# A change to a kernel

A Trainium2 kernel in raw Bass. Each change is traced through the code before it is run; then its result is given, and at the end why.

## The inputs

The reference program's inputs, by name, type and shape:

~~~text
L0_attn_x: float32 [8, 512, 128]
L0_attn_mask: int32 [4, 256]
L0_attn_Wq: float32 [128, 128]
L0_attn_bq: float32 [128]
L0_attn_Wk: float32 [128, 128]
L0_attn_bk: float32 [128]
L0_attn_Wv: float32 [128, 128]
L0_attn_bv: float32 [128]
L0_attn_Wo: float32 [128, 128]
L0_attn_bo: float32 [128]
L0_ffn_sim_matrix: float32 [128, 16]
L0_ffn_gates: float32 [16]
L0_ffn_q_proj: float32 [16, 128, 64]
L0_ffn_k_proj: float32 [16, 128, 64]
L0_ffn_v_proj: float32 [16, 128, 64]
L0_ffn_o_proj: float32 [16, 64, 128]
~~~

## The kernel

This version passes the check below. Parts that the changes do not touch are left out, as marked.

~~~python
from contextlib import ExitStack
import concourse.bass as bass
from concourse import mybir
F32 = mybir.dt.float32
F16 = mybir.dt.float16
BF16 = mybir.dt.bfloat16
ALU = mybir.AluOpType
ACT = mybir.ActivationFunctionType
AX = mybir.AxisListType
P = 128
BIG = 1.0e30
LN_EPS = 1e-5
NORM_EPS = 1e-12
DEN_EPS = 1e-6
def due(count):
    return not isinstance(count, int) or count > 0
class Chain:
    def __init__(self, engine, semaphore, per_pass, index):
        self.engine, self.semaphore, self.n = engine, semaphore, 0
        self.per_pass, self.index = per_pass, index
    def step(self, instruction):
        self.n += 1
        instruction.then_inc(self.semaphore, 1)
        self.engine.wait_ge(self.semaphore, self.index * self.per_pass + self.n)
    def end(self):
        assert self.n == self.per_pass, self.n
def build(nc, x_in, wq_in, bq_in, wk_in, bk_in, wv_in, bv_in, wo_in, bo_in,
          sim_in, gates_in, eq_in, ek_in, ev_in, eo_in, out):
    B, T, D = x_in.shape
    E, _, HD = eq_in.shape
    NT = T // P
    C = 32
    CT = P // C
    NC = T // C
    H, M = 16, 8
    G = 4
    S4 = H // G
    M1 = M + 1
# ... lines 39 to 44 stand in the diff
    ND = NC // DB
    SCALE = float(HD) ** -0.5
    assert D == P and H * M == D and NC == 16 and ND * DB == NC - 1
    ctx = ExitStack()
    with ctx:
        def sb(name, shape, dt=F32):
            return ctx.enter_context(nc.sbuf_tensor(name, shape, dt))
        def sem(name):
            return ctx.enter_context(nc.semaphore(name))
        ident = sb("ident", [P, P])
        ident_bf = sb("ident_bf", [P, P], BF16)
        ones = sb("ones", [P, P])
        future_bf = sb("future_bf", [P, P], BF16)
        past = sb("past", [P, C])
        place_mask = sb("place_mask", [P, S4])
        block_mask = sb("block_mask", [P, VW])
        pair_sel = sb("pair_sel", [P, PAIRS, 2, HD], BF16)
        rank = sb("rank", [P, E])
        half = sb("half", [P, NT])
        neg_half = sb("neg_half", [P, NT])
        half16 = sb("half16", [P, E])
        stage = sb("stage", [P, E, W3])
        w3_hi = sb("w3_hi", [P, E, W3], F16)
        w3_lo = sb("w3_lo", [P, E, W3], F16)
        lin_w = sb("lin_w", [P, 3, D])
        lin_hi = sb("lin_hi", [P, 3, D], F16)
        lin_lo = sb("lin_lo", [P, 3, D], F16)
        wv_raw = sb("wv_raw", [P, D])
        bv_raw = sb("bv_raw", [P, D])
        bv_row = sb("bv_row", [P, D])
# ... lines 75 to 77 left out
        eo = sb("eo", [P, PAIRS, D])
        sim = sb("sim", [P, E])
        sim_sq = sb("sim_sq", [P, E])
        sim_r = sb("sim_r", [P, 4, E])
        sim_hi = sb("sim_hi", [P, E], F16)
        sim_lo = sb("sim_lo", [P, E], F16)
        gates = sb("gates", [P, E])
        sig = sb("sig", [P, 3, E])
        sigmoid = sb("sigmoid", [P, E])
# ... lines 87 to 96 left out
        logit = sb("logit", [P, 2, NT, E])
        gmax = sb("gmax", [P, 8, NT])
        gate_sb = sb("gate_sb", [P, 11, NT, E])
        gexp = sb("gexp", [P, NT, E])
        rw = sb("rw", [P, NT, E])
        rw_prev = sb("rw_prev", [P, NT, E])
# ... lines 103 to 111 left out
        q_groups = sb("q_groups", [P, NC, G, C])
        k_places = sb("k_places", [P, NC, S4, C])
        k_chunks = sb("k_chunks", [P, CT, NT, D])
        v_ones = sb("v_ones", [P, NT, S4, G, M1])
        v_blocks = sb("v_blocks", [P, NC, S4, G, M1])
        scores = sb("scores", [P, NT, CT * G * C])
# ... lines 118 to 122 left out
        q_halves = sb("q_halves", [P, T], F16)
        k_high = sb("k_high", [P, T], F16)
        k_low = sb("k_low", [P, T], F16)
        smax = sb("smax", [P, NT])
        neg_max = sb("neg_max", [P, NT])
        ssum = sb("ssum", [P, NT])
        srec = sb("srec", [P, NT])
        probs = sb("probs", [P, NT, T])
        probs_t = sb("probs_t", [P, NT, T])
        attn_t = sb("attn_t", [P, T])
        rwo = sb("rwo", [P, 2, NT, E])
        rwo_parts = sb("rwo_parts", [P, NT, P], BF16)
        rwo_t = sb("rwo_t", [P, T], BF16)
        mixed = sb("mixed", [P, 2, T])
        x_res = sb("x_res", [P, NT, D])
        res = sb("res", [P, NT, D])
        out_sb = sb("out_sb", [P, NT, D])
        y_ps = [ctx.enter_context(nc.psum_tensor(f"y_ps{n}", [P, 2, 256], F32)) for n in range(2)]
        out_ps = ctx.enter_context(nc.psum_tensor("out_ps", [P, NT, D], F32))
        g_ps = [ctx.enter_context(nc.psum_tensor(f"g_ps{n}", [P, 512], F32)) for n in range(5)]
        next_hi, next_lo = xt_next[:, 0, :], xt_next[:, 1, :]
        xt_hi, xt_lo = xt_now[:, 0, :], xt_now[:, 1, :]
        y_view = [t[:, :, :].rearrange("p a b -> p (a b)")[:, 0:2 * W3] for t in y_ps]
        gate_loaded = sem("gate_loaded")
        experts_loaded = sem("experts_loaded")
        lin_loaded = sem("lin_loaded")
        out_w_loaded = sem("out_w_loaded")
        filled = sem("filled")
# ... lines 151 to 156 stand in the diff
        sim_ready = sem("sim_ready")
        lin_ready = sem("lin_ready")
        w3_ready = sem("w3_ready")
        sim_norm_read = sem("sim_norm_read")
        sim_root = sem("sim_root")
        gates_exp = sem("gates_exp")
        x_loaded = sem("x_loaded")
        stats_step = sem("stats_step")
        row_stats_ready = sem("row_stats_ready")
        var_ready = sem("var_ready")
        rstd_ready = sem("rstd_ready")
        norm_sq_ready = sem("norm_sq_ready")
        norm_ready = sem("norm_ready")
        xn_ready = sem("xn_ready")
        xt_ready = sem("xt_ready")
        xt_hi_ready = sem("xt_hi_ready")
        xt_lo_ready = sem("xt_lo_ready")
        xt_moved = sem("xt_moved")
        logits_ready = sem("logits_ready")
        logits_read = sem("logits_read")
        gate_step = sem("gate_step")
        gate_arg_ready = sem("gate_arg_ready")
        gate_exp_ready = sem("gate_exp_ready")
        rw_ready = sem("rw_ready")
        rw_kept = sem("rw_kept")
        y_ready = [sem("y_ready_v"), sem("y_ready_s")]
        y_added_v = sem("y_added_v")
        y_scaled_s = sem("y_scaled_s")
# ... lines 185 to 234 left out
                with engine.Fori(2, B - 1) as b:
                    body(b, True, True)
                body(B - 1, True, False)
            return run
        def x_of(b):
            return x_in[b].rearrange("(i p) d -> p i d", p=P)
        def out_of(b):
            return out[b].rearrange("(i p) d -> p i d", p=P)
        block = ctx.enter_context(nc.Block())
        @block.sync
        def _(sp):
            sp.dma_start(x[:, :, :], x_of(0)).then_inc(x_loaded, 16)
            sp.dma_start(sim[:, :], sim_in).then_inc(gate_loaded, 16)
            sp.dma_start(gates[:, :], gates_in.partition_broadcast(P)).then_inc(gate_loaded, 16)
            for n, w in enumerate((eq_in, ek_in, ev_in)):
                sp.dma_start(stage[:, :, n * HD:(n + 1) * HD],
                             w.rearrange("e c d -> c e d")).then_inc(experts_loaded, 16)
            sp.dma_start(eo[:, :, :], eo_in.rearrange("(p u) d c -> (u d) p c", u=2))\
              .then_inc(out_w_loaded, 16)
            sp.dma_start(wo[:, :], wo_in).then_inc(out_w_loaded, 16)
            sp.dma_start(bo_row[:, :], bo_in.partition_broadcast(P)).then_inc(out_w_loaded, 16)
            def body(b, attn, norm):
                if norm:
                    sp.wait_ge(xn_ready, (b + 1) * NT)
                    sp.dma_start(x[:, :, :], x_of(b + 1)).then_inc(x_loaded, 16)
                if attn:
                    if due(b - 1):
                        sp.wait_ge(res_ready, b - 1)
# ... lines 263 to 268 stand in the diff
                        sp.dma_start(v_blocks[C * s:C * s + C, j:NC:CT, s, :, :],
                                     v_ones[C * j:C * j + C, :, s, :, :]).then_inc(v_spread, 16)
                if attn:
                    if due(b):
                        sp.wait_ge(out_ready, b)
                    sp.dma_start(out_of(b - 1), out_sb[:, :, :]).then_inc(out_stored, 16)
            passes(body)(sp)
            sp.wait_ge(res_ready, B - 1)
            sp.dma_start(x_res[:, :, :], x_of(B - 1)).then_inc(xr_loaded, 16)
            sp.wait_ge(out_ready, B)
            sp.dma_start(out_of(B - 1), out_sb[:, :, :]).then_inc(out_stored, 16)
            sp.wait_ge(out_stored, 16 * B)
        @block.gpsimd
        def _(pool):
            g = nc.gpsimd
            g.memset(ident[:, :], 0.0).then_inc(filled, 1)
            g.memset(ones[:, :], 1.0)
            g.memset(half[:, :], 0.5)
            g.memset(half16[:, :], 0.5)
            g.memset(neg_half[:, :], -0.5).then_inc(filled, 1)
            pool.wait_ge(filled, 2)
            g.affine_select(out=ident[:, :], in_=ident[:, :], compare_op=ALU.not_equal,
                            fill=1.0, base=0, pattern=[[-1, P]], channel_multiplier=1)\
             .then_inc(ident_ready, 1)
            def norm_powers(n):
                pool.wait_ge(var_ready, n + 1)
                if due(n * NT):
                    pool.wait_ge(xn_ready, n * NT)
# ... lines 297 to 308 left out
            def y_add(b, first, last):
                for n in range(first, last):
                    i, p = n // PAIRS, n % PAIRS
# ... lines 312 to 314 left out
                    pool.wait_ge(y_scaled_s, (b * NT * (PAIRS // 2) + i * (PAIRS // 2) + p // 2 + 1) * 2)
# ... lines 316 to 319 left out
            def y_finish(b, i):
                pool.wait_ge(y_added_s, b * NT * ADDS + (i + 1) * ADDS)
                pool.wait_ge(y_added_v, (b * NT + i + 1) * PAIRS)
# ... lines 323 to 326 left out
                pool.wait_ge(y_summed, b * NT + i + 1)
                if due(b):
                    pool.wait_ge(attn_ready, b)
                if due(b):
                    pool.wait_ge(qk_tr_ready, b)
                odd, even = (y_sum[:, i, u, :].rearrange("p (n d) -> p n d", d=HD).unsqueeze(2)
                             .broadcast_to([P, 3, 2, HD]) for u in range(2))
                g.tensor_tensor(qkv[:, i, :, :, :], odd, even, ALU.add).then_inc(qkv_ready, 1)
            def place_k(b):
                pool.wait_ge(k_ready, b + 1)
                if due(b * NT):
                    pool.wait_ge(score_ready, b * NT)
                for s in range(2, S4):
                    g.tensor_tensor(k_places[:, :, s, :], k_t[:, :].rearrange("p (c t) -> p c t", t=C),
                                    place_mask[:, s:s + 1].unsqueeze(2).broadcast_to([P, NC, C]), ALU.mult)\
                     .then_inc(k_places_ready, 1)
            def state_add(b, first, last):
                for c in range(first, last):
                    pool.wait_ge(d_masked, b * ND + c // DB + 1)
                    if c == 0:
                        if due(b * NT):
                            pool.wait_ge(la_ready, b * NT)
                    else:
                        if due(b * (NC - 1) + c):
                            pool.wait_ge(state_ready, b * (NC - 1) + c)
                    g.tensor_tensor(state[:, c + 1, :], state[:, c, :], d_state[:, c, :], ALU.add)\
                     .then_inc(state_ready, 1)
            norm_powers(0)
# ... lines 355 to 371 stand in the diff
            for s in range(S4):
                rows = slice(C * s, C * s + C)
                consts.step(g.affine_select(out=past[rows, :], in_=past[rows, :], compare_op=ALU.is_ge,
# ... lines 375 to 388 stand in the diff
                                            pattern=[[-2, PAIRS], [-1, 2], [0, HD]],
                                            channel_multiplier=1))
            consts.end()
            g.memset(y_sum[:, 0, 0, 0:1], 0.0).then_inc(const_ready, 1)
            def body(b, attn, norm):
                place_k(b)
                y_add(b, 0, 8)
                if attn:
                    residual(b - 1)
                y_add(b, 8, 12)
                state_add(b, 0, 3)
                y_add(b, 12, 16)
                state_add(b, 3, 6)
                if norm:
                    norm_powers(b + 1)
                state_add(b, 6, 9)
                y_add(b, 16, 20)
                state_add(b, 9, 12)
                y_add(b, 20, 22)
                state_add(b, 12, 15)
                y_add(b, 22, 24)
                y_finish(b, 0)
                y_add(b, 24, 28)
                y_finish(b, 1)
                y_add(b, 28, 30)
                y_finish(b, 2)
                y_add(b, 30, 32)
                y_finish(b, 3)
# ... lines 417 to 419 left out
        def _(act):
            a_ = nc.scalar
# ... lines 422 to 426 left out
            act.dma_start(bv_raw[:, :], bv_in.partition_broadcast(P)).then_inc(lin_loaded, 16)
            act.wait_ge(gate_loaded, 16 * 2)
            a_.activation(sig[:, 0, :], gates[:, :], ACT.Exp, scale=-1.0).then_inc(gates_exp, 1)
            def xt_high(n):
# ... lines 431 to 435 left out
                a_.activation(next_hi, g_ps[4][:, :], ACT.Copy).then_inc(xt_hi_ready, 1)
            def gate_exp(n):
                act.wait_ge(gate_arg_ready, n + 1)
                a_.activation(gexp[:, :, :], gate_sb[:, 10, :, :], ACT.Exp).then_inc(gate_exp_ready, 1)
            def y_scale(b, first, last):
                for n in range(first, last):
                    i, p = n // PAIRS, n % PAIRS
# ... lines 443 to 453 left out
                    for u in range(2):
                        dst = acc_s[:, i, u, :] if p == 1 else y_tmp[:, count % TMP, u, :]
                        a_.activation(dst, y_view[1][:, u * W3:(u + 1) * W3], ACT.Copy,
                                      scale=rw[:, i, 2 * p + u:2 * p + u + 1]).then_inc(y_scaled_s, 1)
            def elu_pieces(b):
                for n in range(2):
# ... lines 460 to 462 left out
                    a_.activation(elu_e[:, n, :], g_ps[2 + n][:, :], ACT.Exp, bias=bqk[:, n:n + 1])\
                      .then_inc(elu_parts, 1)
                    a_.activation(elu_r[:, n, :], g_ps[2 + n][:, :], ACT.Relu, bias=bqk[:, n:n + 1])\
                      .then_inc(elu_parts, 1)
            def group_q(b, first, last):
# ... lines 468 to 470 left out
                for g in range(first, last):
                    rows = slice(C * g, C * g + C)
                    a_.activation(q_groups[rows, :, g, :],
                                  q_t[rows, :].rearrange("p (c t) -> p c t", t=C), ACT.Copy)\
                      .then_inc(q_groups_ready, 1)
            def chunk_k(b, first, last):
# ... lines 477 to 479 left out
                for j in range(first, last):
                    rows = slice(C * j, C * j + C)
                    a_.activation(k_chunks[rows, j, :, :],
                                  g_ps[2][rows, :].rearrange("p (i f) -> p i f", f=D), ACT.Copy)\
                      .then_inc(k_chunks_ready, 1)
            def soft_exp(a, i):
# ... lines 486 to 491 left out
                a_.activation(probs[:, i, 0:n], g_ps[i % 2][:, 0:n], ACT.Exp, bias=neg_max[:, i:i + 1],
                              scale=SCALE, accum_out=ssum[:, i:i + 1]).then_inc(probs_ready, 1)
            def probs_out(a, i):
                act.wait_ge(probs_tr_ready, a * NT + i + 1)
                if due(a):
                    act.wait_ge(attn_ready, a)
                a_.activation(probs_t[:, 0:i + 1, i * P:(i + 1) * P],
                              g_ps[i % 2][:, 0:(i + 1) * P].rearrange("p (k q) -> p k q", q=P), ACT.Copy)\
                  .then_inc(probs_t_ready, 1)
            def qk_high(a):
                act.wait_ge(qk_tr_ready, a + 1)
                if due(a):
                    act.wait_ge(s_ready, a * NT)
                a_.activation(q_halves[:, :], g_ps[0][:, :], ACT.Copy).then_inc(qk_high_ready, 1)
                a_.activation(k_high[:, :], g_ps[1][:, :], ACT.Copy).then_inc(qk_high_ready, 1)
            def attn_out(a):
                act.wait_ge(attn_ready, a + 1)
                if due(a):
                    act.wait_ge(mixed_ready, a * PAIRS)
                a_.activation(attn_t[:, :], g_ps[0][:, :], ACT.Copy).then_inc(attn_t_ready, 1)
                act.wait_ge(rwo_tr_ready, a + 1)
                if due(a):
                    act.wait_ge(rwb_ready, a * PAIRS)
                a_.activation(rwo_t[:, :], g_ps[1].bitcast(BF16)[:, 0:T], ACT.Copy)\
                  .then_inc(rwo_t_ready, 1)
            def val_out(b):
                act.wait_ge(val_tr_ready, b + 1)
                if due(b):
                    act.wait_ge(wo_added, b)
# ... lines 521 to 530 stand in the diff
                if attn:
                    qk_high(b - 1)
                y_scale(b, 2, 4)
                group_q(b, 0, 2)
                y_scale(b, 4, 6)
                group_q(b, 2, 4)
                if attn:
                    soft_exp(b - 1, 0)
                chunk_k(b, 0, 2)
                if attn:
                    soft_exp(b - 1, 1)
                y_scale(b, 6, 8)
                chunk_k(b, 2, 4)
                if attn:
                    soft_exp(b - 1, 2)
                y_scale(b, 8, 10)
                if attn:
                    soft_exp(b - 1, 3)
                y_scale(b, 10, 12)
                if attn:
                    probs_out(b - 1, 0)
                y_scale(b, 12, 14)
                if attn:
                    probs_out(b - 1, 1)
                y_scale(b, 14, 16)
                if attn:
                    probs_out(b - 1, 2)
                    probs_out(b - 1, 3)
# ... lines 559 to 579 left out
        def _(dve):
# ... lines 581 to 585 left out
            def variance(n):
                st = Chain(dve, stats_step, STATS, n)
# ... lines 588 to 594 left out
            def normalise(n, st):
# ... lines 596 to 598 left out
                v.tensor_scalar(nrm[:, 1, :], nrm[:, 4, :], float(D), None, ALU.mult)\
# ... lines 600 to 602 left out
                for i in range(NT):
                    v.tensor_scalar(xn[:, i, :], x[:, i, :], mv[:, i, 0:1], rstd[:, i:i + 1],
                                    ALU.subtract, ALU.mult).then_inc(xn_ready, 1)
# ... lines 606 to 610 left out
            def xt_low(n):
                dve.wait_ge(xt_hi_ready, n + 1)
                v.tensor_tensor(next_lo, g_ps[4][:, :], next_hi, ALU.subtract).then_inc(xt_lo_ready, 1)
            def xt_move(n):
                dve.wait_ge(xt_lo_ready, n + 1)
                if due(n * YN // 2):
                    dve.wait_ge(y_ready[0], n * YN // 2)
                if due(n * YN // 2):
                    dve.wait_ge(y_ready[1], n * YN // 2)
                v.tensor_copy(xt_now[:, :, :], xt_next[:, :, :]).then_inc(xt_moved, 1)
            GATES = 19
            def over_e(t):
                return t.unsqueeze(2).broadcast_to([P, NT, E])
            def over_i(t):
                return t.unsqueeze(1).broadcast_to([P, NT, E])
# ... lines 626 to 630 left out
            def gate_logits(n):
                st = Chain(dve, gate_step, GATES, n)
                dve.wait_ge(logits_ready, n + 1)
                v.tensor_tensor(logit[:, 0, :, :], g_ps[2][:, 0:NT * E].rearrange("p (i e) -> p i e", e=E),
                                over_e(nrm[:, 3, :]), ALU.mult).then_inc(logits_read, 1)
                dve.wait_ge(logits_read, n + 1)
                st.step(v.tensor_tensor(logits, logit[:, 0, :, :], over_i(sigmoid[:, :]), ALU.subtract))
                st.step(v.tensor_reduce(top, logits, AX.X, ALU.max))
                st.step(v.tensor_scalar(top_relu, top, 0.0, None, ALU.max))
                v.scalar_tensor_tensor(out=gate_sb[:, 10, :, :], in0=logits, scalar=0.0, in1=over_e(top_relu),
                                       op0=ALU.max, op1=ALU.subtract).then_inc(gate_arg_ready, 1)
                return st
            def gate_first(st):
                st.step(v.tensor_tensor(below, logits, over_e(top), ALU.subtract))
                st.step(v.scalar_tensor_tensor(out=ranked, in0=below, scalar=0.0, in1=over_i(rank[:, :]),
                                               op0=ALU.is_ge, op1=ALU.mult))
                st.step(v.tensor_reduce(top_rank, ranked, AX.X, ALU.max))
                st.step(v.tensor_tensor(first, ranked, over_e(top_rank), ALU.is_ge))
            def gate_second(st):
# ... lines 650 to 652 left out
                st.step(v.tensor_tensor(below2, rest, over_e(second), ALU.subtract))
                st.step(v.scalar_tensor_tensor(out=ranked2, in0=below2, scalar=0.0, in1=over_i(rank[:, :]),
                                               op0=ALU.is_ge, op1=ALU.mult))
            def gate_active(n, st):
                st.step(v.tensor_reduce(second_rank, ranked2, AX.X, ALU.max))
                st.step(v.tensor_tensor(both, ranked2, over_e(second_rank), ALU.is_ge))
# ... lines 659 to 676 left out
            def y_add(b, first, last):
                for n in range(first, last):
                    i, p = n // PAIRS, n % PAIRS
# ... lines 680 to 698 left out
            def values(b):
# ... lines 700 to 704 left out
                v.tensor_tensor(v_ones[:, :, :, :, 0:M].rearrange("p i s g m -> p (i s g) m"),
                                g_ps[4][:, :].rearrange("p (a m) -> p a m", m=M),
                                bv_row[:, :].unsqueeze(1).broadcast_to([P, NT, D]), ALU.add)\
                 .then_inc(v_ready, 1)
            def elu(b, first, last):
                for n in range(first, last):
                    dst, ready = ((q_t, q_ready), (k_t, k_ready))[n]
                    dve.wait_ge(elu_parts, b * 4 + 2 * n + 2)
                    if n == 0:
                        if due(b * NT):
                            dve.wait_ge(la_ready, b * NT)
                        if due(b * G):
                            dve.wait_ge(q_groups_ready, b * G)
                    else:
                        if due(b):
                            dve.wait_ge(k_tok_ready, b)
                        if due(b * S4):
                            dve.wait_ge(k_places_ready, b * S4)
                    v.scalar_tensor_tensor(out=dst[:, :], in0=elu_e[:, n, :], scalar=1.0, in1=elu_r[:, n, :],
                                           op0=ALU.min, op1=ALU.add).then_inc(ready, 1)
            def place_k(b):
# ... lines 726 to 728 left out
                for s in range(2):
                    v.tensor_scalar(k_places[:, :, s, :], k_t[:, :].rearrange("p (c t) -> p c t", t=C),
                                    place_mask[:, s:s + 1], None, ALU.mult).then_inc(k_places_ready, 1)
            def mask_scores(b, i):
# ... lines 733 to 735 left out
                v.tensor_tensor(scores[:, i, :].rearrange("p (a q) -> p a q", q=C),
                                g_ps[3 + i % 2][:, :].rearrange("p (a q) -> p a q", q=C),
                                past[:, :].unsqueeze(1).broadcast_to([P, CT * G, C]), ALU.mult)\
# ... lines 739 to 747 left out
            def la_values(b, n):
                st = Chain(dve, den_step, 2, b * 2 + n)
# ... lines 750 to 753 left out
                st.step(v.tensor_scalar(den[:, n, 0, :].unsqueeze(2), o[:, :, M:M1], DEN_EPS, None, ALU.add))
                st.step(v.reciprocal(den[:, n, 1, :], den[:, n, 0, :]))
                v.tensor_tensor(val[:, 2 * n:2 * n + 2, :].rearrange("p i (a m) -> p (i a) m", m=M),
                                o[:, :, 0:M], den[:, n, 1, :].unsqueeze(2).broadcast_to([P, 2 * H, M]),
                                ALU.mult).then_inc(val_ready, 1)
            def qk_low(a):
                dve.wait_ge(qk_high_ready, 2 * a + 1)
                v.tensor_tensor(q_halves[HD:P, :], g_ps[0][HD:P, :], q_halves[HD:P, :], ALU.subtract)\
                 .then_inc(qk_low_ready, 1)
                dve.wait_ge(qk_high_ready, 2 * a + 2)
                v.tensor_tensor(k_low[:, :], g_ps[1][:, :], k_high[:, :], ALU.subtract)\
# ... lines 765 to 773 left out
                    dve.wait_ge(probs_ready, a * NT)
                v.tensor_scalar(neg_max[:, i:i + 1], smax[:, i:i + 1], -SCALE, None, ALU.mult)\
                 .then_inc(neg_max_ready, 1)
            def output_weights(a):
                st = Chain(dve, rwo_step, 5, a)
                dve.wait_ge(probs_ready, (a + 1) * NT)
                dve.wait_ge(rw_kept, a + 1)
                if due(a):
                    dve.wait_ge(rwo_tr_ready, a)
                st.step(v.reciprocal(srec[:, :], ssum[:, :]))
                st.step(v.tensor_tensor(rwo[:, 0, :, :], rw_prev[:, :, :], over_e(srec[:, :]), ALU.mult))
                st.step(v.tensor_copy(rwo_parts[:, :, 0:E], rwo[:, 0, :, :]))
                st.step(v.tensor_tensor(rwo[:, 1, :, :], rwo[:, 0, :, :], rwo_parts[:, :, 0:E], ALU.subtract))
                st.step(v.tensor_copy(rwo_parts[:, :, E:2 * E], rwo[:, 1, :, :]))
                v.tensor_tensor(rwo_parts[:, :, 2 * E:3 * E], rwo[:, 1, :, :], rwo_parts[:, :, E:2 * E],
                                ALU.subtract).then_inc(rwo_ready, 1)
                st.end()
            def mix(a, p):
                dve.wait_ge(rwb_ready, a * PAIRS + p + 1)
                dve.wait_ge(attn_t_ready, a + 1)
                if due(a * PAIRS + max(p - 1, 0)):
                    dve.wait_ge(pair_added, a * PAIRS + max(p - 1, 0))
                v.tensor_tensor(mixed[:, p % 2, :], g_ps[p % 2][:, :], attn_t[:, :], ALU.mult)\
                 .then_inc(mixed_ready, 1)
            def finish(a):
                dve.wait_ge(pair_added, (a + 1) * PAIRS)
                dve.wait_ge(res_ready, a + 1)
                if due(a * 16):
# ... lines 802 to 811 stand in the diff
            v.tensor_copy(sim_r[:, 0, :], g_ps[0][:, 0:E]).then_inc(sim_norm_read, 1)
# ... lines 813 to 818 stand in the diff
            consts.step(v.tensor_tensor(sim_r[:, 0, :], sim[:, :], sim_r[:, 3, :], ALU.mult))
# ... lines 820 to 851 stand in the diff
                y_add(b, 2, 4)
                if attn:
                    qk_low(b - 1)
                values(b)
                y_add(b, 4, 6)
                place_k(b)
                if attn:
                    row_max(b - 1, 0)
                    row_max(b - 1, 1)
# ... lines 861 to 866 stand in the diff
                if norm:
                    row_stats(b + 1, 0, 2)
                if attn:
                    row_max(b - 1, 3)
                y_add(b, 10, 12)
                mask_states(b, 0)
                mask_scores(b, 2)
                if norm:
                    row_stats(b + 1, 2, NT)
                y_add(b, 12, 14)
                mask_scores(b, 3)
                mask_states(b, 1)
                if norm:
                    st = variance(b + 1)
                y_add(b, 14, 16)
                mask_states(b, 2)
                if attn:
                    output_weights(b - 1)
                y_add(b, 16, 18)
                mask_states(b, 3)
                if norm:
                    normalise(b + 1, st)
                y_add(b, 18, 20)
                mask_states(b, 4)
                if norm:
                    xt_low(b + 1)
                if attn:
                    mix(b - 1, 0)
# ... lines 895 to 898 left out
                if norm:
                    gate = gate_logits(b + 1)
                la_values(b, 0)
                y_add(b, 22, 24)
                if norm:
                    gate_first(gate)
# ... lines 905 to 907 left out
                if norm:
                    gate_second(gate)
# ... lines 910 to 919 left out
                if norm:
                    xt_move(b + 1)
                y_add(b, 30, 32)
                keep_weights(b)
                if norm:
                    gate_active(b + 1, gate)
# ... lines 926 to 934 left out
            for p in range(PAIRS):
# ... lines 936 to 938 left out
        def _(pe):
# ... lines 940 to 945 left out
                if done is not None:
                    last.then_inc(done, 1)
            pe.wait_ge(ident_ready, 1)
            pe.wait_ge(dve_const_step, 1)
            t_.matmul(g_ps[0][:, 0:E], ones[:, :], sim_sq[:, :], start=True, stop=True).then_inc(sim_norm, 1)
            def tile(t, i):
                return t[:, i * P:(i + 1) * P]
            def xn_transpose(n):
                pe.wait_ge(xn_ready, (n + 1) * NT)
                if due(n * NT):
                    pe.wait_ge(score_masked, n * NT)
                for i in range(NT):
                    last = t_.transpose(tile(g_ps[4], i), xn[:, i, :], ident[:, :])
                last.then_inc(xt_ready, 1)
            def gate_logits(n):
                pe.wait_ge(xt_lo_ready, n + 1)
                if due(n * ND):
                    pe.wait_ge(d_masked, n * ND)
                for i in range(NT):
                    product(g_ps[2][:, i * E:(i + 1) * E], (tile(next_hi, i), tile(next_lo, i)),
                            (sim_hi[:, :], sim_lo[:, :]), logits_ready if i == NT - 1 else None)
            def y_pairs(b, first, last):
                for n in range(first, last):
                    i, p = n // PAIRS, n % PAIRS
                    if n % 2 == 0:
                        if due(b * YN + n):
                            pe.wait_ge(y_added_v, b * YN + n)
                    else:
# ... lines 974 to 979 stand in the diff
            def projections(b):
                pe.wait_ge(xt_moved, b + 1)
                if due(b):
                    pe.wait_ge(val_t_ready, b)
                for n in range(2):
                    if n == 1:
                        if due(b * 2):
                            pe.wait_ge(val_ready, b * 2)
                    product(g_ps[2 + n][:, :], (lin_hi[:, n, :], lin_lo[:, n, :]),
                            (xt_hi[:, :], xt_lo[:, :]), proj_ready)
                for i in range(NT):
                    product(tile(g_ps[4], i), (tile(xt_hi, i), tile(xt_lo, i)),
                            (lin_hi[:, 2, :], lin_lo[:, 2, :]), proj_ready if i == NT - 1 else None)
            def k_to_tokens(b):
                pe.wait_ge(k_ready, b + 1)
                pe.wait_ge(elu_parts, b * 4 + 2)
                for i in range(NT):
                    last = t_.transpose(tile(g_ps[2], i), tile(k_t, i), ident[:, :])
                last.then_inc(k_tok_ready, 1)
            def score(b, i):
                pe.wait_ge(k_places_ready, (b + 1) * S4)
                pe.wait_ge(q_groups_ready, (b + 1) * G)
                if i == 0:
                    pe.wait_ge(elu_parts, b * 4 + 4)
                elif i == 1:
                    pe.wait_ge(v_ready, b + 1)
                else:
                    if due(b * NT + i - 1):
                        pe.wait_ge(score_masked, b * NT + i - 1)
                for j in range(CT):
                    c = i * CT + j
                    last = t_.matmul(tile(g_ps[3 + i % 2], j),
                                     k_places[:, c, :, :].rearrange("p s t -> p (s t)"),
                                     q_groups[:, c, :, :].rearrange("p g t -> p (g t)"), start=True, stop=True)
                last.then_inc(score_ready, 1)
            def chunk_states(b, n):
# ... lines 1016 to 1023 left out
                for m in range(DB):
                    c = n * DB + m
                    i, j = c // CT, c % CT
                    last = t_.matmul(g_ps[2 + n % 2][:, m * VW:(m + 1) * VW], k_chunks[:, j, i, :],
# ... lines 1028 to 1030 left out
            def la_tile(b, i, norm):
# ... lines 1032 to 1041 left out
                for j in range(CT):
                    c = i * CT + j
                    t_.matmul(o[C * j:C * j + C, :], q_t[:, c * C:(c + 1) * C],
                              state[:, c, :].rearrange("p (s g m) -> p g s m", s=S4, g=G),
                              start=True, stop=False, skip_group_check=True)
                for g in range(G):
                    for j in range(CT):
                        c = i * CT + j
                        last = t_.matmul(o[C * j:C * j + C, g * S4 * M1:(g + 1) * S4 * M1],
                                         scores[:, i, (j * G + g) * C:(j * G + g + 1) * C],
                                         v_blocks[:, c, :, g, :], start=False, stop=(g == G - 1),
# ... lines 1053 to 1070 left out
            def qk_transpose(a):
                pe.wait_ge(qkv_ready, (a + 1) * NT)
                if due(a * PAIRS):
                    pe.wait_ge(mixed_ready, a * PAIRS)
# ... lines 1075 to 1101 left out
            def attend(a):
# ... lines 1103 to 1108 left out
                pe.wait_ge(rwo_ready, a + 1)
                for i in range(NT):
                    last = t_.transpose(g_ps[1].bitcast(BF16)[:, i * P:(i + 1) * P], rwo_parts[:, i, :],
                                        ident_bf[:, :])
                last.then_inc(rwo_tr_ready, 1)
            def spread_weights(a, p):
                pe.wait_ge(rwo_t_ready, a + 1)
                if p < 2:
                    pe.wait_ge(attn_t_ready, a + 1)
                else:
                    if due(a * PAIRS + p - 1):
                        pe.wait_ge(mixed_ready, a * PAIRS + p - 1)
                t_.matmul(g_ps[p % 2][:, :], pair_sel[:, p, :, :].rearrange("p u d -> p (u d)"), rwo_t[:, :],
                          start=True, stop=True).then_inc(rwb_ready, 1)
            def add_pair(a, p):
                pe.wait_ge(mixed_ready, a * PAIRS + p + 1)
                for i in range(NT):
                    last = t_.matmul(out_ps[:, i, :], mixed[:, p % 2, i * P:(i + 1) * P], eo[:, p, :],
                                     start=False, stop=(p == PAIRS - 1 and i == NT - 1),
                                     skip_group_check=True)
                last.then_inc(pair_added, 1)
            def output_pair(a, p):
                add_pair(a, p)
                if p + 2 < PAIRS:
                    spread_weights(a, p + 2)
            xn_transpose(0)
            pe.wait_ge(sim_ready, 1)
            gate_logits(0)
# ... lines 1137 to 1144 stand in the diff
                    qk_transpose(b - 1)
                y_pairs(b, 2, 4)
                k_to_tokens(b)
                y_pairs(b, 4, 6)
                if attn:
                    soft_scores(b - 1, 0)
                    soft_scores(b - 1, 1)
                    start_output(b - 1)
                y_pairs(b, 6, 8)
                if attn:
                    soft_scores(b - 1, 2)
                score(b, 0)
                score(b, 1)
                y_pairs(b, 8, 10)
                if attn:
                    soft_scores(b - 1, 3)
                chunk_states(b, 0)
                y_pairs(b, 10, 12)
                score(b, 2)
                if attn:
                    probs_transpose(b - 1, 0)
                y_pairs(b, 12, 14)
                score(b, 3)
                chunk_states(b, 1)
                if attn:
                    probs_transpose(b - 1, 1)
                y_pairs(b, 14, 16)
                chunk_states(b, 2)
# ... lines 1173 to 1190 left out
                if norm:
                    gate_logits(b + 1)
# ... lines 1193 to 1227 left out
            for p in range(PAIRS):
# ... lines 1229 to 1232 left out
def kernel(**inputs):
# ... lines 1234 to 1239 left out
    for name in _INS:
        a = _np.ascontiguousarray(inputs[name])
        arrays[name] = a
        args.append(nc.dram_tensor(name, a.shape, _mybir.dt.from_np(a.dtype), kind="ExternalInput").ap())
    shape = inputs["L0_attn_x"].shape
    args.append(nc.dram_tensor("out", shape, _mybir.dt.float32, kind="ExternalOutput").ap())
# ... lines 1246 to 1248 left out
~~~

## The check

Each version is built for the chip and then run in the instruction-level simulator with its race detector on. The run must end, and the outputs must be finite and agree with the reference within bounds. A version can fail by a data race, a semaphore race, a deadlock, NaN or inf, wrong values, a read of memory that it has not written, or a refusal by the build. The simulator fills memory that was never written with NaN and refuses most reads of bytes that still belong to an earlier tile.

## Change 1, to the kernel above

~~~diff
--- before.py
+++ after.py
@@ -39,6 +39,7 @@
     VW = H * M1
     W3 = 3 * HD
     PAIRS = E // 2
+    W3_PARTS = 4
     YN = NT * PAIRS
     TMP = 4
     DB = 3
@@ -151,6 +152,10 @@
         ident_ready = sem("ident_ready")
         const_step = sem("const_step")
         const_ready = sem("const_ready")
+        rank_ready = sem("rank_ready")
+        places_ready = sem("places_ready")
+        zeros_ready = sem("zeros_ready")
+        blocks_zero = sem("blocks_zero")
         dve_const_step = sem("dve_const_step")
         w3_hi_ready = sem("w3_hi_ready")
         sim_norm = sem("sim_norm")
@@ -263,6 +268,8 @@
                     sp.dma_start(x_res[:, :, :], x_of(b - 1)).then_inc(xr_loaded, 16)
                 if due(b * NT):
                     sp.wait_ge(la_ready, b * NT)
+                if isinstance(b, int) and b == 0:
+                    sp.wait_ge(blocks_zero, 1)
                 sp.wait_ge(v_ready, b + 1)
                 for s in range(S4):
                     for j in range(CT):
@@ -355,17 +362,24 @@
             pool.wait_ge(sim_norm_read, 1)
             g.tensor_tensor(sim_r[:, 1, :], sim_r[:, 0, :], half16[:, :], ALU.pow).then_inc(sim_root, 1)
             for e in range(E):
-                g.memset(rank[:, e:e + 1], float(E - e))
+                last = g.memset(rank[:, e:e + 1], float(E - e))
+            last.then_inc(rank_ready, 1)
             for t in (past, place_mask, block_mask):
                 g.memset(t[:, :], 1.0)
             g.memset(v_ones[:, :, :, :, :], 1.0)
-            g.memset(pair_sel[:, :, :, :], 0.0)
-            g.memset(q_groups[:, :, :, :], 0.0)
             g.memset(state[:, 0, :], 0.0)
             g.memset(future_bf[:, :], 0.0).then_inc(filled, 1)
             pool.wait_ge(filled, 3)
             pool.wait_ge(ident_ready, 1)
             consts = Chain(pool, const_step, 19, 0)
+            for side, base in ((1, 0), (-1, M - 1)):
+                for s in range(S4):
+                    rows = slice(C * s, C * s + C)
+                    consts.step(g.affine_select(out=place_mask[rows, :], in_=place_mask[rows, :],
+                                                compare_op=ALU.is_ge, fill=0.0, base=base,
+                                                pattern=[[-side * M, S4]], channel_multiplier=side))
+            g.memset(pair_sel[:, :, :, :], 0.0).then_inc(places_ready, 1)
+            g.memset(v_blocks[:, :, :, :, :], 0.0).then_inc(blocks_zero, 1)
             consts.step(g.tensor_copy(ident_bf[:, :], ident[:, :]))
             consts.step(g.affine_select(out=future_bf[:, :], in_=future_bf[:, :], compare_op=ALU.is_ge,
                                         fill=-BIG, base=0, pattern=[[-1, P]], channel_multiplier=1))
@@ -375,14 +389,10 @@
                                             fill=0.0, base=0, pattern=[[1, C]], channel_multiplier=-1))
             view = block_mask[:, :].rearrange("p (s g m) -> p s g m", s=S4, g=G)
             for side, base in ((1, 0), (-1, M - 1)):
-                for s in range(S4):
-                    rows = slice(C * s, C * s + C)
-                    consts.step(g.affine_select(out=place_mask[rows, :], in_=place_mask[rows, :],
-                                                compare_op=ALU.is_ge, fill=0.0, base=base,
-                                                pattern=[[-side * M, S4]], channel_multiplier=side))
                 consts.step(g.affine_select(out=view, in_=view, compare_op=ALU.is_ge, fill=0.0, base=base,
                                             pattern=[[-side * M, S4], [-side * M * S4, G], [0, M1]],
                                             channel_multiplier=side))
+            pool.wait_ge(places_ready, 1)
             for part in range(3):
                 consts.step(g.affine_select(out=pair_sel[:, :, :, :], in_=pair_sel[:, :, :, :],
                                             compare_op=ALU.not_equal, fill=1.0, base=-E * part,
@@ -521,10 +531,12 @@
                 a_.activation(val_t[:, :], g_ps[2][:, :], ACT.Copy).then_inc(val_t_ready, 1)
             xt_high(0)
             act.wait_ge(experts_loaded, 16 * 3)
-            a_.activation(w3_hi[:, :, :], stage[:, :, :], ACT.Copy).then_inc(w3_hi_ready, 1)
+            for n in range(W3_PARTS):
+                part = slice(n * E // W3_PARTS, (n + 1) * E // W3_PARTS)
+                a_.activation(w3_hi[:, part, :], stage[:, part, :], ACT.Copy).then_inc(w3_hi_ready, 1)
             gate_exp(0)
             act.wait_ge(lin_loaded, 16 * 6)
-            act.wait_ge(const_ready, 1)
+            act.wait_ge(zeros_ready, 1)
             def body(b, attn, norm):
                 elu_pieces(b)
                 y_scale(b, 0, 2)
@@ -802,10 +814,12 @@
                     dve.wait_ge(out_stored, a * 16)
                 v.tensor_tensor(out_sb[:, :, :], out_ps[:, :, :], res[:, :, :], ALU.add)\
                  .then_inc(out_ready, 1)
+            for t in (k_chunks, rwo_parts):
+                v.memset(t[tuple(slice(None) for _ in t.shape)], 0.0)
             row_stats(0, 0, NT)
             st = variance(0)
             dve.wait_ge(gate_loaded, 16 * 2)
-            consts = Chain(dve, dve_const_step, 11, 0)
+            consts = Chain(dve, dve_const_step, 10, 0)
             consts.step(v.tensor_tensor(sim_sq[:, :], sim[:, :], sim[:, :], ALU.mult))
             normalise(0, st)
             dve.wait_ge(sim_norm, 1)
@@ -813,6 +827,7 @@
             dve.wait_ge(gates_exp, 1)
             consts.step(v.tensor_scalar(sig[:, 1, :], sig[:, 0, :], 1.0, None, ALU.add))
             consts.step(v.reciprocal(sigmoid[:, :], sig[:, 1, :]))
+            v.memset(q_groups[:, :, :, :], 0.0).then_inc(zeros_ready, 1)
             dve.wait_ge(sim_root, 1)
             consts.step(v.tensor_scalar(sim_r[:, 2, :], sim_r[:, 1, :], NORM_EPS, None, ALU.max))
             consts.step(v.reciprocal(sim_r[:, 3, :], sim_r[:, 2, :]))
@@ -820,32 +835,37 @@
             consts.step(v.tensor_copy(sim_hi[:, :], sim_r[:, 0, :]))
             v.tensor_tensor(sim_lo[:, :], sim_r[:, 0, :], sim_hi[:, :], ALU.subtract).then_inc(sim_ready, 1)
             xt_low(0)
+            xt_move(0)
+            gate = gate_logits(0)
             dve.wait_ge(lin_loaded, 16 * 6)
             by_place = "p (g s m) -> p s g m"
+            v.tensor_copy(bv_row[:, :].rearrange("p (s g m) -> p s g m", g=G, m=M),
+                          bv_raw[:, :].rearrange(by_place, g=G, m=M))
             consts.step(v.tensor_copy(lin_w[:, 2, :].rearrange("p (s g m) -> p s g m", g=G, m=M),
                                       wv_raw[:, :].rearrange(by_place, g=G, m=M)))
-            consts.step(v.tensor_copy(bv_row[:, :].rearrange("p (s g m) -> p s g m", g=G, m=M),
-                                      bv_raw[:, :].rearrange(by_place, g=G, m=M)))
             consts.step(v.tensor_copy(lin_hi[:, :, :], lin_w[:, :, :]))
             v.tensor_tensor(lin_lo[:, :, :], lin_w[:, :, :], lin_hi[:, :, :], ALU.subtract)\
              .then_inc(lin_ready, 1)
-            for t in (k_chunks, v_blocks, rwo_parts):
-                v.memset(t[tuple(slice(None) for _ in t.shape)], 0.0)
-            dve.wait_ge(const_ready, 1)
-            gate = gate_logits(0)
+            dve.wait_ge(rank_ready, 1)
             gate_first(gate)
+            def w3_low(n):
+                part = slice(n * E // W3_PARTS, (n + 1) * E // W3_PARTS)
+                dve.wait_ge(w3_hi_ready, n + 1)
+                v.tensor_tensor(w3_lo[:, part, :], stage[:, part, :], w3_hi[:, part, :], ALU.subtract)\
+                 .then_inc(w3_ready, 1)
+            w3_low(0)
             gate_second(gate)
-            xt_move(0)
-            dve.wait_ge(w3_hi_ready, 1)
-            v.tensor_tensor(w3_lo[:, :, :], stage[:, :, :], w3_hi[:, :, :], ALU.subtract)\
-             .then_inc(w3_ready, 1)
             gate_active(0, gate)
             gate_weights(0)
+            dve.wait_ge(places_ready, 1)
             consts.step(v.memset(wait_pad[:, :], 0.0))
             consts.end()
             def body(b, attn, norm):
                 elu(b, 0, 1)
                 y_add(b, 0, 2)
+                if isinstance(b, int) and b == 0:
+                    for n in range(1, W3_PARTS):
+                        w3_low(n)
                 elu(b, 1, 2)
                 if attn and (not isinstance(b, int) or b > 1):
                     finish(b - 2)
@@ -861,6 +881,8 @@
                 y_add(b, 6, 8)
                 if attn:
                     row_max(b - 1, 2)
+                if isinstance(b, int) and b == 0:
+                    dve.wait_ge(const_ready, 1)
                 mask_scores(b, 0)
                 y_add(b, 8, 10)
                 mask_scores(b, 1)
@@ -974,6 +996,8 @@
                         if due(b * YN + n - 1):
                             pe.wait_ge(y_scaled_s, b * YN + n - 1)
                     cols = slice(2 * p, 2 * p + 2)
+                    if isinstance(b, int) and b == 0 and i == 0:
+                        pe.wait_ge(w3_ready, p * W3_PARTS // PAIRS + 1)
                     product(y_view[n % 2], (tile(xt_hi, i), tile(xt_lo, i)),
                             (w3_hi[:, cols, :].rearrange("p a b -> p (a b)"),
                              w3_lo[:, cols, :].rearrange("p a b -> p (a b)")), y_ready[n % 2])
@@ -1137,8 +1161,7 @@
             pe.wait_ge(lin_ready, 1)
             def body(b, attn, norm):
                 projections(b)
-                if isinstance(b, int) and b == 0:
-                    pe.wait_ge(w3_ready, 1)
+                if isinstance(b, int) and b == 1:
                     pe.wait_ge(const_ready, 1)
                 y_pairs(b, 0, 2)
                 if attn:
~~~

### Trace

1. The diff in order.
 - `W3_PARTS = 4`.
 - Four semaphores: `rank_ready`, `places_ready`, `zeros_ready`, `blocks_zero`.
 - SP, pass 0: waits `blocks_zero` before the `v_blocks` DMAs.
 - Pool: `rank` gets an increment; the `pair_sel` memset moves; the `q_groups` memset leaves; the `place_mask` selects come first; a `v_blocks` memset is added.
 - Pool: a `places_ready` wait precedes the `pair_sel` selects.
 - ACT: `w3_hi` is made in four parts; the `const_ready` wait becomes `zeros_ready`.
 - DVE: memsets of `k_chunks` and `rwo_parts` go to the front; the chain is 10 instead of 11; the `q_groups` memset moves in; `xt_move(0)` and `gate_logits(0)` come earlier; `bv_row` loses its step; `w3_low` runs in four parts, three of them in pass 0; `const_ready` is waited before `mask_scores(0, 0)`.
 - PE: a `w3_ready` wait per pair in pass 0; `const_ready` waited in pass 1 only.

2. Sizes. `NC == 16` with C = 32 gives T = 512, NT = 4. `y_add` and `y_finish` on Pool end with 32 items, so PAIRS = 8 and E = 16. Each part holds 4 experts, that is, 2 pairs.

3. Do the chains still count right? Pool: `place_mask` 2*4 = 8, `ident_bf` 1, `future_bf` 1, `past` 4, `block_mask` 2, `pair_sel` 3, total 19, matching `Chain(pool, const_step, 19, 0)`. DVE: `sim_sq`, two sigmoid steps, `sim_r` 2, 3 and 0, `sim_hi`, `lin_w`, `lin_hi`, `wait_pad` make 10. Both `end()` asserts hold.

4. Is `rank` complete when DVE reads it? Sixteen memsets are issued and only the last carries the increment. The Trainium skill's GPSIMD page says that each core takes the next instruction after finishing its share of the previous one, and that an instruction completes when all eight cores are done. The last memset's completion therefore covers the other fifteen. `dve.wait_ge(rank_ready, 1)` stands directly before `gate_first(gate)`, the first reader.

5. Can DVE's `place_k(0)` see an unfinished `place_mask`? It no longer follows `const_ready`. The eight selects are chain steps, each waited by Pool before the next instruction issues. Then comes `g.memset(pair_sel...).then_inc(places_ready, 1)`. DVE waits `places_ready` 1 before `wait_pad` and the body. The selects' input, the 1.0 memset, is covered by `pool.wait_ge(filled, 3)`. Closed.

6. `v_ones`: Pool fills it with 1.0 and DVE's `values(0)` overwrites columns 0:M, now before DVE's `const_ready` wait. The fill precedes the third `filled` increment, which precedes the selects, which precede `places_ready`. DVE has waited on that, so the overwrite follows the fill.

7. `pair_sel`: zeroed, `places_ready` reaches 1, Pool waits, then three selects run. PE reads it in `spread_weights`, which belongs to attention and so to pass 1 onwards.

8. `v_blocks`: the writer is now Pool, with `blocks_zero`. SP's wait is guarded by `isinstance(b, int) and b == 0`. The call of pass 0 is among left-out lines, but `Fori(2, B - 1)` and the `b > 1` test in DVE show that passes 0 and 1 are unrolled with integer `b`. The wait precedes the first spreading DMA. PE reads blocks filled by those DMAs; its wait is on a left-out line the diff does not touch.

9. `q_groups` and `k_chunks`: both are now zeroed by DVE. The `k_chunks` memset is the first DVE instruction and the `q_groups` memset comes later, with `zeros_ready`. Several chain steps lie between them, and the PSUM page of the Trainium skill calls the VectorE queue strict FIFO. ACT waits `zeros_ready` 1 before its body, so `group_q` and `chunk_k` write after the zeros; PE reads both only behind ACT's increments. `rwo_parts` is later written by DVE itself, well behind intervening chain waits.

10. Can PE overwrite `g_ps[2]` under `gate_logits(0)`? `projections(0)` writes that bank. `xt_moved` used to come after the logits read, and now it comes before, so it no longer protects. In the new order DVE runs the read, waits `logits_read` 1, then copies `lin_w`, and only `lin_lo` gives `lin_ready`. PE's `pe.wait_ge(lin_ready, 1)` stands before the body. The protection moved to that wait and is whole.

11. Can the early `gate_logits(0)` hang? It needs `logits_ready` 1 from PE, which needs `xn_ready`, `sim_ready` and `xt_lo_ready`, all given by earlier DVE instructions. PE's `lin_ready` wait comes after its own `gate_logits(0)`. `xt_low(0)` needs `xt_hi_ready`, which ACT gives before `experts_loaded`. No cycle.

12. `bv_row` is written with no increment and read by `values(0)`. The Vector page warns that a same-engine read-after-write is not safe by itself. Here the following `lin_w` step is waited for, and `lin_hi`, `lin_lo` and the gate steps run between. PE's projections that precede `values` also depend on `lin_ready`. Closed.

13. Weight parts. Experts 0-3, 4-7, 8-11, 12-15 map to `w3_ready` 1 to 4. PE's `p * 4 // 8 + 1` gives p = 0,1: 1; p = 2,3: 2; p = 6,7: 4. Columns 2p, 2p+1 agree: p = 7 takes 14, 15. `w3_low(n)` waits `w3_hi_ready` n + 1, so the high part is covered too. Tiles i = 1 to 3 follow p = 7 of tile 0, which saw 4.

14. Deadlock through the body? PE pairs 0 and 1 need `w3_ready` 1, given before `gate_second`. Pair 2 needs 2, given after DVE's `elu(0, 0, 1)` and `y_add(0, 0, 2)`. Those need the projections, ACT's `elu_pieces(0)` and pair 0, all earlier on PE. PE reaches `k_to_tokens` after pair 3, which needs part 1 only, emitted before `elu(0, 1, 2)`. ACT makes its four parts before `gate_exp(0)`, and `w3_low(0)` needs only the first. Every wait is met.

15. Removed `const_ready` waits. DVE waits it before `mask_scores(0, 0)`, ahead of every read of `past` and, through `mask_states`, of `block_mask`. PE in pass 0 uses `ident` (behind `ident_ready`). `state[:, 0, :]` is zeroed by Pool ahead of `const_ready`; it is read in `la_tile`, whose waits are left out, but its `scores` are masked by DVE after `const_ready`. `ident_bf`, `future_bf` and `pair_sel` serve attention, and PE waits in pass 1 before `y_pairs` and `qk_transpose`. Pool's path to `const_ready` needs nothing from the body.

16. No fault was met. The riskiest access is PE's write of `g_ps[2]` in `projections(0)`, closed by `lin_ready` now following the logits read. The left-out `la_tile` waits leave a small remainder. The forecast is that the version passes.

Verdict before the run: it passes the check (chance of passing: 90 in 100).

### Result

The version passed the check.

## Why change 1 passed

A near version read memory that it had not written, or went out of bounds:

~~~text
RuntimeError: Attempt to read data for sbuf tensor v_blocks (id: 68) accessed memory that's partially uninitialized
~~~

From that version to this one:

~~~diff
--- before.py
+++ after.py
@@ -156,4 +156,5 @@
         places_ready = sem("places_ready")
         zeros_ready = sem("zeros_ready")
+        blocks_zero = sem("blocks_zero")
         dve_const_step = sem("dve_const_step")
         w3_hi_ready = sem("w3_hi_ready")
@@ -268,4 +269,6 @@
                 if due(b * NT):
                     sp.wait_ge(la_ready, b * NT)
+                if isinstance(b, int) and b == 0:
+                    sp.wait_ge(blocks_zero, 1)
                 sp.wait_ge(v_ready, b + 1)
                 for s in range(S4):
@@ -377,4 +380,5 @@
                                                 pattern=[[-side * M, S4]], channel_multiplier=side))
             g.memset(pair_sel[:, :, :, :], 0.0).then_inc(places_ready, 1)
+            g.memset(v_blocks[:, :, :, :, :], 0.0).then_inc(blocks_zero, 1)
             consts.step(g.tensor_copy(ident_bf[:, :], ident[:, :]))
             consts.step(g.affine_select(out=future_bf[:, :], in_=future_bf[:, :], compare_op=ALU.is_ge,
~~~

The easiest place to break is `v_blocks`. The change takes it out of the DVE loop `for t in (k_chunks, v_blocks, rwo_parts)`, which zeroed it in the passing kernel.

The DMAs do not fill the tensor. Each writes `v_blocks[C * s:C * s + C, j:NC:CT, s, :, :]`, so a partition receives only its own one of S4 = 4 places: 16 * 36 = 576 of 16 * 4 * 36 = 2304 elements. The other 1728 come from a memset alone. PE's matmul takes `v_blocks[:, c, :, g, :]`, all four places.

Here `g.memset(v_blocks[:, :, :, :, :], 0.0).then_inc(blocks_zero, 1)` writes them, and `sp.wait_ge(blocks_zero, 1)` keeps the first DMAs behind it, so the zeros cannot land on copied values.

The near version has neither line, nor the semaphore. The message names `v_blocks` as "partially uninitialized", which fits three quarters unwritten; the reader is likely the `la_tile` matmul, which the message does not name. The deciding rule comes from the code's slices and the message: every byte that a matmul reads must have been written. The memset without SP's wait was not run.

The other moved protections also hold: `lin_ready` now follows the read of `g_ps[2]`, and `places_ready` covers `place_mask` and `v_ones`.

On a chip. No chip run of this version is shown, and a pass in the simulator leaves that open.

The trace in hindsight. Step 8 decided it: it names Pool as the new writer of `v_blocks` and the SP wait before the first DMA. It is incomplete in "PE reads blocks filled by those DMAs", since the DMAs fill 576 of 2304 elements per partition and the memset supplies the rest; step 16 therefore ranks another access as riskiest.

Recounted and right: 19 and 10 chain steps, PAIRS 8, `w3_ready` values 1 to 4.

Steps 8 and 15 leaned on left-out waits, of PE on the spreading DMAs and of `la_tile` on `state`. The pass shows no race or hang there in the simulator.

To carry over. When a change moves or drops the zero fill of a buffer that DMAs later fill in part, count the elements the DMAs write against those the matmul reads, then check that the new fill exists and that the first DMA waits for it.
